# Two-layer residual graph kernel in raw Bass: masked cosine attention streamed by row blocks, with a resident uint8 adjacency reused for the second aggregation

A Trainium2 kernel in raw Bass, reviewed for correctness before it was run.

## The reference

~~~python
import numpy as np
import jax
import jax.numpy as jnp
def _softmax(x, axis=-1):
    return jax.nn.softmax(x, axis=axis)
def _gelu(x):
    return jax.nn.gelu(x, approximate=True)
def _silu(x):
    return jax.nn.silu(x)
def _sigmoid(x):
    return jax.nn.sigmoid(x)
def _layernorm(x, axis=-1, eps=1e-05):
    m = jnp.mean(x, axis=axis, keepdims=True)
    v = jnp.var(x, axis=axis, keepdims=True)
    return (x - m) / jnp.sqrt(v + eps)
def _scatter_add(tgt, idx, src, axis=0):
    return tgt.at[idx].add(src)
def _segment_sum(src, seg, n):
    return jax.ops.segment_sum(src, seg, n)
kernel_name = 'mk_adj_resnorm_d2_adj_r2_215f1f'
def setup_inputs(seed: int=0):
    np.random.seed(seed)
    _w = jnp.asarray
    def _rec_inputs():
        import jax
        import jax.numpy as jnp
        _gk = jax.random.key(seed)
        x = -0.000929 + 1 * jax.random.normal(jax.random.fold_in(_gk, 1), (4096, 128), jnp.float32)
        _w = (1.0 + jnp.arange(4096, dtype=jnp.float32)) ** (-0.5)
        _w = _w / _w.mean()
        _pij = jnp.clip(0.000488281 * _w[:, None] * _w[None, :], 0.0, 1.0)
        _a = jax.random.uniform(jax.random.fold_in(_gk, 2), (4096, 4096)) < _pij
        _a = jnp.logical_or(_a, jnp.eye(4096, dtype=bool))
        _af = _a.astype(jnp.float32)
        adj = _af
        return (x, adj)
    x, adj = _rec_inputs()
    def _L0_gnn_setup():
        import jax, jax.numpy as jnp
        import numpy as np
        N = 4096
        D = 128
        EDGE_P = 0.005
        key = jax.random.key(seed)
        kx, ka, kb = jax.random.split(key, 3)
        x = jax.random.normal(kx, (N, D), dtype=jnp.float32)
        adj = (jax.random.uniform(ka, (N, N)) < EDGE_P).astype(jnp.float32)
        adj = jnp.maximum(adj, jnp.eye(N, dtype=jnp.float32))
        beta = jax.random.uniform(kb, (1,), dtype=jnp.float32)
        return {'x': x, 'adj': adj, 'beta': beta}
    _L0_gnn_all = _L0_gnn_setup()
    _L0_gnn_in = {k: v for k, v in _L0_gnn_all.items() if k in ('beta',)}
    del _L0_gnn_all
    def _L1_gnn_setup():
        import jax, jax.numpy as jnp
        import numpy as np
        N = 5000
        IN_C = 128
        OUT_C = 128
        key = jax.random.key(seed)
        k1, k2, k3 = jax.random.split(key, 3)
        x = jax.random.normal(k1, (N, IN_C), dtype=jnp.float32)
        edge_index = jax.random.uniform(k2, (N, N), dtype=jnp.float32)
        limit = float(np.sqrt(6.0 / (IN_C + OUT_C)))
        weight = jax.random.uniform(k3, (IN_C, OUT_C), dtype=jnp.float32, minval=-limit, maxval=limit)
        return {'x': x, 'edge_index': edge_index, 'weight': weight}
    _L1_gnn_all = _L1_gnn_setup()
    _L1_gnn_in = {k: v for k, v in _L1_gnn_all.items() if k in ('weight',)}
    del _L1_gnn_all
    return {'x': x, 'adj': adj, 'L0_gnn_beta': _L0_gnn_in['beta'], 'L1_gnn_weight': _L1_gnn_in['weight']}
def reference(x, adj, L0_gnn_beta, L1_gnn_weight):
    import jax
    import jax.numpy as jnp
    def _L0_gnn_ref(x, adj, beta):
        import jax, jax.numpy as jnp
        import numpy as np
        N = 4096
        D = 128
        EDGE_P = 0.005
        norm2 = jnp.linalg.norm(x, axis=1, keepdims=True)
        cos = beta[0] * (x @ x.T) / (norm2 @ norm2.T + 1e-07)
        masked = cos + (1.0 - adj) * -1000000000.0
        P = jax.nn.softmax(masked, axis=1)
        return P @ x
    def _L1_gnn_ref(x, edge_index, weight):
        import jax, jax.numpy as jnp
        import numpy as np
        N = 5000
        IN_C = 128
        OUT_C = 128
        support = jnp.matmul(x, weight)
        output = jnp.matmul(edge_index, support)
        return output
    x = _layernorm(x + _L0_gnn_ref(x, adj, L0_gnn_beta), axis=-1)
    x = _layernorm(x + _L1_gnn_ref(x, adj, L1_gnn_weight), axis=-1)
    return x
_drawn_inputs = setup_inputs
def setup_inputs(seed=0):
    import zlib
    import numpy as np
    out = dict(_drawn_inputs(seed))
    spreads = {}
    factors = {}
    for name, (base, spread) in spreads.items():
        noise = np.random.default_rng([zlib.crc32(name.encode()), seed]).standard_normal(out[name].shape)
        drawn = base * np.exp(spread * noise) if base else spread * noise
        out[name] = jnp.asarray(drawn.astype(out[name].dtype))
    for name, factor in factors.items():
        out[name] = (out[name] * factor).astype(out[name].dtype)
    return out
~~~

## The kernel

A first version; none has passed the check yet.

The kernel computes both layers on one core. It normalises x into split fp16 rows, forms scores as three fp16 matmuls, applies the transposed adjacency as a mask after an exponential bounded by `-|beta|`, and accumulates numerator and denominator together through a ones column in `xaug`. Each finished block of 512 rows is layer-normed, stored and multiplied by the weight while the next block's scores run. The transposed adjacency stays in SBUF as uint8, so the second layer only widens it to bf16 through a four-slot ring shared by VectorE and ScalarE and multiplies it by the stored support, split into high and low fp16.

~~~python
from contextlib import ExitStack
import concourse.bass as bass
from concourse import mybir
F32 = mybir.dt.float32
F16 = mybir.dt.float16
BF16 = mybir.dt.bfloat16
U8 = mybir.dt.uint8
I32 = mybir.dt.int32
ALU = mybir.AluOpType
ACT = mybir.ActivationFunctionType
AX = mybir.AxisListType
RMAX = bass.bass_isa.ReduceOp.max
RADD = bass.bass_isa.ReduceOp.add
P = 128
EPS_LN = 1e-5
EPS_COS = 1e-7
def resnorm_graph_kernel(nc, x, adj, beta, weight, x1_dram, sup_dram, q_dram, out):
    N, D = x.shape
    BI = 512
    NB = N // BI
    IT = BI // P
    NT = N // P
    UT = 4
    NU = NT // UT
    WT = 2 * UT
    NW = NT // WT
    XC = 2 * D + 1
    ESC = 2.0 ** 15
    USC = 2.0 ** 15
    assert D == P and NB % 2 == 0 and NW > 1
    with ExitStack() as ctx:
        def sb(name, shape, dt):
            return ctx.enter_context(nc.sbuf_tensor(name, shape, dt))
        def sem(name):
            return ctx.enter_context(nc.semaphore(name))
        adjT = sb("adjT", [P, NB, NT, BI], U8)
        stage = sb("stage", [P, 2, IT, UT * P], F32)
        uT = sb("uT", [P, 2, N], F16)
        xaug = sb("xaug", [P, NT, XC], F16)
        E = sb("E", [P, UT, BI], F32)
        eh = sb("eh", [P, UT, BI], F16)
        el = sb("el", [P, UT, BI], F16)
        xres = sb("xres", [P, IT, D], F32)
        h = sb("h", [P, IT, D], F32)
        x1 = sb("x1", [P, IT, D], F32)
        x1T = sb("x1T", [P, IT * P], F32)
        sup32 = sb("sup32", [P, IT, D], F32)
        sup2 = sb("sup2", [P, IT, 2, D], F16)
        w_sb = sb("w_sb", [P, D], F32)
        ident = sb("ident", [P, P], F32)
        identb = sb("identb", [P, P], BF16)
        zeros = sb("zeros", [P, P], F16)
        n2 = sb("n2", [P, NT], F32)
        rn = sb("rn", [P, NT], F32)
        q = sb("q", [P, NT], F32)
        rnu = sb("rnu", [P, NT], F32)
        half_pow = sb("half_pow", [P, NT], F32)
        sc = sb("sc", [P, 16], F32)
        stats = sb("stats", [P, 8, 6], F32)
        mean = sb("mean", [P, 8], F32)
        tmp = sb("tmp", [P, 3, 8], F32)
        rstd = sb("rstd", [P, 8], F32)
        rden = sb("rden", [P, IT], F32)
        xfull = adjT[:, NB - 1, :, :].rearrange("p t i -> p (t i)").bitcast(F32).rearrange("p (t d) -> p t d", d=D)
        work = adjT[:, NB - 2, :, :].rearrange("p t i -> p (t i)").bitcast(F32).rearrange("p (t d) -> p t d", d=D)
        xsc = adjT[:, NB - 3, :, :].rearrange("p t i -> p (t i)").bitcast(F32).rearrange("p (t d) -> p t d", d=D)
        sup_all = uT[:, :, :].rearrange("p a (t d) -> p (a t) d", d=2 * D)
        adjb = E[:, :, :].rearrange("p a i -> p (a i)").bitcast(BF16).rearrange("p (s i) -> p s i", i=2 * BI)
        C_RMAX, C_QMAX, C_FRO, C_G0, C_G1, C_G2 = 0, 1, 2, 3, 4, 5
        C_PX, C_PF, C_XS, C_XI, C_SS, C_SI, C_B, C_BS, C_BB, C_T = 6, 7, 8, 9, 10, 11, 12, 13, 14, 15
        def col(c):
            return sc[:, c:c + 1]
        psum = ctx.enter_context(nc.psum_tensor("psum", [P, 8, 512], F32))
        S = [psum[:, b, :] for b in range(2)]
        T = [psum[:, 2 + b, :].bitcast(BF16).rearrange("p (t i) -> p t i", i=BI) for b in range(2)]
        O = [psum[:, 4 + b, :] for b in range(IT)]
        CB = [4, 0]
        x_in = sem("x_in")
        w_in = sem("w_in")
        beta_in = sem("beta_in")
        adj_in = [sem(f"adj_in{b}") for b in range(2)]
        xres_in = sem("xres_in")
        consts = sem("consts")
        pro = sem("pro")
        gp = sem("gp")
        uT_filled = sem("uT_filled")
        uT_hi = sem("uT_hi")
        uT_lo = sem("uT_lo")
        slot_filled = sem("slot_filled")
        slot_done = sem("slot_done")
        mask_filled = sem("mask_filled")
        mask_stored = sem("mask_stored")
        masked = sem("masked")
        hi_done = sem("hi_done")
        lo_done = sem("lo_done")
        pv_done = sem("pv_done")
        o_read = sem("o_read")
        chain = sem("chain")
        stats_done = sem("stats_done")
        rstd_done = sem("rstd_done")
        x1_done = sem("x1_done")
        x1_stored = sem("x1_stored")
        sup_hi = sem("sup_hi")
        sup_split = sem("sup_split")
        u_done = sem("u_done")
        sup_stored = sem("sup_stored")
        sup_in = sem("sup_in")
        adjb_v = sem("adjb_v")
        adjb_a = sem("adjb_a")
        agg_done = sem("agg_done")
        c_ready = sem("c_ready")
        c_read = sem("c_read")
        x1_in = [sem(f"x1_in{b}") for b in range(2)]
        y_done = sem("y_done")
        y_stored = sem("y_stored")
        adj_v = adj.rearrange("(b t p) (u c) -> b u p t c", p=P, t=IT, c=UT * P)
        x_v = x.rearrange("(b t p) d -> b p t d", p=P, t=IT)
        x1_v = x1_dram.rearrange("(b t p) d -> b p t d", p=P, t=IT)
        sup_v = sup_dram.rearrange("(b t p) d -> b p t d", p=P, t=IT)
        sup_l = sup_dram.rearrange("(t p) d -> p t d", p=P)
        out_v = out.rearrange("(b t p) d -> b p t d", p=P, t=IT)
        block = ctx.enter_context(nc.Block())
        def slots_before(b):
            return b * (NT + 2) - 2
        def slot_of(b, w, k):
            if isinstance(b, int) and b == 0:
                return w * WT + k
            if isinstance(w, int) and w == 0:
                return slots_before(b) + k + (1 if k >= UT + 2 else 0)
            return slots_before(b) + 2 + w * WT + k
        def bank_of(b, w, k):
            late = not (isinstance(b, int) and b == 0) and isinstance(w, int) and w == 0 and k >= UT + 2
            return (k + late) % 2
        def first(b, w):
            return isinstance(b, int) and b == 0 and isinstance(w, int) and w == 0
        @block.sync
        def _(sp):
            for c in range(4):
                s = slice(c * NT // 4, (c + 1) * NT // 4)
                sp.dma_start(xfull[:, s, :], x.rearrange("(t p) d -> p t d", p=P)[:, s, :]).then_inc(x_in, 16)
            sp.dma_start(w_sb[:, :], weight).then_inc(w_in, 16)
            sp.dma_start(col(C_B), beta.rearrange("(a b) -> a b", a=1).to_broadcast([P, 1])).then_inc(beta_in, 16)
            def load_unit(b, u, slot):
                sp.dma_start(stage[:, slot, :, :], adj_v[b, u, :, :, :]).then_inc(adj_in[slot], 16)
            def load_units(b, w):
                for s in range(2):
                    if not first(b, w):
                        sp.wait_ge(mask_filled, (b * NU + 2 * w + s - 1) * 2)
                    load_unit(b, 2 * w + s, s)
            def store_block(b):
                sp.wait_ge(x1_done, b + 1)
                sp.dma_start(x1_v[b], x1[:, :, :]).then_inc(x1_stored, 16)
                sp.wait_ge(sup_split, b + 1)
                sp.dma_start(sup_v[b], sup2[:, :, :, :].rearrange("p t a d -> p t (a d)")).then_inc(sup_stored, 16)
            def load_xres(b):
                sp.dma_start(xres[:, :, :], x_v[b]).then_inc(xres_in, 16)
            load_xres(0)
            load_units(0, 0)
            with sp.Fori(1, NW) as w:
                load_units(0, w)
            with sp.Fori(1, NB) as b:
                load_units(b, 0)
                load_units(b, 1)
                store_block(b - 1)
                load_xres(b)
                with sp.Fori(2, NW) as w:
                    load_units(b, w)
            store_block(NB - 1)
            sp.wait_ge(slot_filled, slots_before(NB))
            sp.wait_ge(sup_stored, 16 * NB)
            sp.dma_start(sup_all, sup_l).then_inc(sup_in, 16)
            sp.wait_ge(x1_stored, 16 * NB)
            for r in range(NB):
                if r >= 2:
                    sp.wait_ge(y_stored, 16 * (r - 1))
                sp.dma_start(stage[:, r % 2, :, 0:D], x1_v[r]).then_inc(x1_in[r % 2], 16)
                if r >= 1:
                    sp.wait_ge(y_done, r)
                    sp.dma_start(out_v[r - 1], stage[:, (r - 1) % 2, :, 2 * D:3 * D]).then_inc(y_stored, 16)
            sp.wait_ge(y_done, NB)
            sp.dma_start(out_v[NB - 1], stage[:, (NB - 1) % 2, :, 2 * D:3 * D]).then_inc(y_stored, 16)
            sp.wait_ge(y_stored, 16 * NB)
        @block.gpsimd
        def _(pool):
            nc.gpsimd.memset(ident[:, :], 0.0).then_inc(consts, 1)
            nc.gpsimd.memset(zeros[:, :], 0.0).then_inc(consts, 1)
            nc.gpsimd.memset(xaug[:, :, D:D + 1], 1.0).then_inc(consts, 1)
            nc.gpsimd.memset(half_pow[:, :], -0.5).then_inc(consts, 1)
            pool.wait_ge(consts, 4)
            nc.gpsimd.affine_select(out=ident[:, :], in_=ident[:, :], compare_op=ALU.not_equal, fill=1.0,
                                    base=0, pattern=[[-1, P]], channel_multiplier=1).then_inc(consts, 1)
            pool.wait_ge(consts, 5)
            nc.gpsimd.tensor_copy(identb[:, :], ident[:, :]).then_inc(consts, 1)
            pool.wait_ge(pro, 3)
            nc.gpsimd.tensor_tensor(rn[:, :], n2[:, :], half_pow[:, :], ALU.pow).then_inc(gp, 1)
            pool.wait_ge(pro, 7)
            nc.gpsimd.partition_all_reduce(sc[:, C_G0:C_G0 + 2], sc[:, C_RMAX:C_RMAX + 2], P, RMAX).then_inc(gp, 1)
            nc.gpsimd.partition_all_reduce(col(C_G2), col(C_FRO), P, RADD).then_inc(gp, 1)
            def rsqrt_rows(done, c):
                pool.wait_ge(stats_done, done)
                nc.gpsimd.tensor_tensor(rstd[:, c:c + IT], rstd[:, c:c + IT], half_pow[:, 0:IT],
                                        ALU.pow).then_inc(rstd_done, 1)
            with pool.Fori(1, NB + 1) as b:
                rsqrt_rows(b, 0)
            for r in range(NB):
                rsqrt_rows(NB + r + 1, IT * (r % 2))
        @block.scalar
        def _(act):
            for g in range(NT // 4):
                act.wait_ge(uT_filled, g + 1)
                nc.scalar.activation(uT[:, 0, g * 512:(g + 1) * 512], psum[:, g % 4, :], ACT.Copy).then_inc(uT_hi, 1)
            act.wait_ge(pro, 10)
            def exp_tile(b, w, k):
                c = slot_of(b, w, k)
                n = b * NT + w * WT + k
                act.wait_ge(slot_filled, c + 1)
                if not (first(b, w) and k < UT):
                    act.wait_ge(lo_done, n - UT + 1)
                nc.scalar.activation(E[:, k % UT, :], S[bank_of(b, w, k)], ACT.Exp,
                                     bias=col(C_BB), scale=col(C_BS)).then_inc(slot_done, 1)
            def store_masks(b, w, k):
                p = (b * NT + w * WT + k) // 2 if isinstance(b, int) and isinstance(w, int) else b * (NT // 2) + w * UT + k // 2
                act.wait_ge(mask_filled, p + 1)
                nc.scalar.activation(adjT[:, b, bass.ds(w * WT + k, 2), :], T[(k // 2) % 2], ACT.Copy).then_inc(mask_stored, 1)
            def rows_T(slot):
                act.wait_ge(slot_filled, slot + 1)
                nc.scalar.activation(x1T[:, :], S[0], ACT.Copy).then_inc(slot_done, 1)
            def sup_out(b, slot):
                act.wait_ge(slot_filled, slot + 1)
                if not isinstance(b, int) or b > 0:
                    act.wait_ge(sup_split, b)
                nc.scalar.activation(sup32[:, :, :].rearrange("p t d -> p (t d)"), S[1], ACT.Copy,
                                     scale=col(C_SS)).then_inc(slot_done, 1)
            def step(b, w):
                for k in range(0, WT, 2):
                    store_masks(b, w, k)
                    exp_tile(b, w, k)
                    exp_tile(b, w, k + 1)
            step(0, 0)
            with act.Fori(1, NW) as w:
                step(0, w)
            with act.Fori(1, NB) as b:
                for k in range(0, UT + 2, 2):
                    store_masks(b, 0, k)
                    exp_tile(b, 0, k)
                    exp_tile(b, 0, k + 1)
                rows_T(slots_before(b) + UT + 2)
                store_masks(b, 0, UT + 2)
                exp_tile(b, 0, UT + 2)
                exp_tile(b, 0, UT + 3)
                sup_out(b - 1, slots_before(b) + WT + 1)
                with act.Fori(1, NW) as w:
                    step(b, w)
            rows_T(slots_before(NB))
            sup_out(NB - 1, slots_before(NB) + 1)
            for r in range(NB // 2):
                with act.Fori(0, NT // 4) as g:
                    for s in (1, 3):
                        if r == 0:
                            act.wait_ge(lo_done, NB * NT)
                        m = r * NT + g * 4 + s
                        act.wait_ge(agg_done, m - 3 + 4)
                        nc.scalar.activation(adjb[:, s, :].rearrange("p (b i) -> p b i", i=BI),
                                             adjT[:, 2 * r:2 * r + 2, g * 4 + s, :], ACT.Copy).then_inc(adjb_a, 1)
        @block.vector
        def _(dve):
            dve.wait_ge(x_in, 64)
            nc.vector.tensor_tensor(work, xfull, xfull, ALU.mult).then_inc(pro, 1)
            dve.wait_ge(pro, 1)
            nc.vector.tensor_reduce(n2[:, :], work, op=ALU.add, axis=AX.X).then_inc(pro, 1)
            dve.wait_ge(pro, 2)
            nc.vector.tensor_scalar_max(n2[:, :], n2[:, :], 1e-36).then_inc(pro, 1)
            dve.wait_ge(gp, 1)
            nc.vector.reciprocal(q[:, :], rn[:, :]).then_inc(pro, 1)
            nc.vector.reduce_max(col(C_RMAX), rn[:, :], AX.X).then_inc(pro, 1)
            dve.wait_ge(pro, 4)
            nc.vector.reduce_max(col(C_QMAX), q[:, :], AX.X).then_inc(pro, 1)
            dve.wait_ge(w_in, 16)
            nc.vector.tensor_tensor_reduce(out=x1[:, 0, :], in0=w_sb[:, :], in1=w_sb[:, :], scale=1.0, scalar=0.0,
                                           op0=ALU.mult, op1=ALU.add, accum_out=col(C_FRO)).then_inc(pro, 1)
            nc.vector.tensor_scalar_mul(rnu[:, :], rn[:, :], USC).then_inc(pro, 1)
            dve.wait_ge(pro, 8)
            for t in range(NT):
                last = nc.vector.tensor_scalar_mul(work[:, t, :], xfull[:, t, :], rnu[:, t:t + 1])
                if t % 4 == 3:
                    last.then_inc(u_done, 1)
            dve.wait_ge(beta_in, 16)
            nc.vector.tensor_scalar_mul(col(C_BS), col(C_B), 1.0 / (USC * USC)).then_inc(pro, 1)
            nc.vector.tensor_scalar(col(C_BB), col(C_B), -1.0, col(C_B), ALU.mult, ALU.min).then_inc(pro, 1)
            dve.wait_ge(gp, 3)
            nc.vector.tensor_scalar(sc[:, C_PX:C_PX + 1].bitcast(I32), col(C_G1).bitcast(I32), 0x7F800000, None,
                                    ALU.bitwise_and).then_inc(pro, 1)
            nc.vector.tensor_scalar(sc[:, C_PF:C_PF + 1].bitcast(I32), col(C_G2).bitcast(I32), 0x7F800000, None,
                                    ALU.bitwise_and).then_inc(pro, 1)
            dve.wait_ge(pro, 12)
            nc.vector.reciprocal(col(C_XS), col(C_PX)).then_inc(pro, 1)
            nc.vector.tensor_scalar_mul(col(C_XI), col(C_PX), 2.0 ** -14).then_inc(pro, 1)
            dve.wait_ge(pro, 14)
            nc.vector.tensor_scalar(xsc, xfull, col(C_XS), 2.0 ** 14, ALU.mult, ALU.mult).then_inc(pro, 1)
            dve.wait_ge(pro, 15)
            nc.vector.tensor_copy(xaug[:, :, 0:D], xsc).then_inc(pro, 1)
            dve.wait_ge(pro, 16)
            nc.vector.tensor_tensor(xaug[:, :, D + 1:XC], xsc, xaug[:, :, 0:D], ALU.subtract).then_inc(pro, 1)
            nc.vector.tensor_scalar_max(col(C_T), col(C_PF), 1e-30).then_inc(pro, 1)
            dve.wait_ge(pro, 18)
            nc.vector.reciprocal(col(C_SS), col(C_T)).then_inc(pro, 1)
            nc.vector.tensor_scalar_mul(col(C_SI), col(C_T), 1.0).then_inc(pro, 1)
            for g in range(NT // 4):
                dve.wait_ge(uT_hi, g + 1)
                nc.vector.tensor_tensor(uT[:, 1, g * 512:(g + 1) * 512], psum[:, g % 4, :],
                                        uT[:, 0, g * 512:(g + 1) * 512], ALU.subtract).then_inc(uT_lo, 1)
            def mask_tile(b, w, k):
                n = b * NT + w * WT + k
                p = b * (NT // 2) + w * UT + k // 2
                dve.wait_ge(slot_done, slot_of(b, w, k) + 1)
                dve.wait_ge(mask_stored, p + 1)
                nc.vector.scalar_tensor_tensor(out=E[:, k % UT, :], in0=E[:, k % UT, :], scalar=ESC,
                                               in1=adjT[:, b, w * WT + k, :], op0=ALU.mult,
                                               op1=ALU.mult).then_inc(masked, 1)
            def split_hi(n, k, fresh=False):
                dve.wait_ge(masked, n + 1)
                if not fresh:
                    dve.wait_ge(pv_done, n - UT + 1)
                nc.vector.tensor_copy(eh[:, k % UT, :], E[:, k % UT, :]).then_inc(hi_done, 1)
            def split_lo(n, k):
                dve.wait_ge(hi_done, n + 1)
                nc.vector.tensor_tensor(el[:, k % UT, :], E[:, k % UT, :], eh[:, k % UT, :],
                                        ALU.subtract).then_inc(lo_done, 1)
            def step(b, w, ks=range(WT)):
                for k in ks:
                    n = b * NT + w * WT + k
                    mask_tile(b, w, k)
                    if not (first(b, w) and k == 0):
                        split_lo(n - 1, k - 1)
                    split_hi(n, k, first(b, w) and k < UT)
            def layer_stats(src, o, base):
                for t in range(IT):
                    last = nc.vector.bn_stats(stats[:, o + t, :], src(t))
                last.then_inc(chain, 1)
                dve.wait_ge(chain, base + 1)
                s_ = slice(o, o + IT)
                nc.vector.tensor_tensor(tmp[:, 0, s_], stats[:, s_, 1], stats[:, s_, 4], ALU.add)
                nc.vector.tensor_tensor(tmp[:, 1, s_], stats[:, s_, 1], stats[:, s_, 4], ALU.subtract)
                nc.vector.tensor_tensor(tmp[:, 2, s_], stats[:, s_, 2], stats[:, s_, 5], ALU.add).then_inc(chain, 1)
                dve.wait_ge(chain, base + 2)
                nc.vector.tensor_scalar(tmp[:, 2, s_], tmp[:, 2, s_], 1.0 / D, EPS_LN, ALU.mult, ALU.add)
                nc.vector.scalar_tensor_tensor(out=tmp[:, 1, s_], in0=tmp[:, 1, s_], scalar=0.25, in1=tmp[:, 1, s_],
                                               op0=ALU.mult, op1=ALU.mult)
                nc.vector.tensor_scalar_mul(mean[:, s_], tmp[:, 0, s_], 0.5).then_inc(chain, 1)
                dve.wait_ge(chain, base + 3)
                nc.vector.tensor_tensor(rstd[:, s_], tmp[:, 1, s_], tmp[:, 2, s_], ALU.add).then_inc(stats_done, 1)
            def normalise(dst, src, o, done):
                dve.wait_ge(rstd_done, done)
                for t in range(IT):
                    last = nc.vector.tensor_scalar(dst(t), src(t), mean[:, o + t:o + t + 1],
                                                   rstd[:, o + t:o + t + 1], ALU.subtract, ALU.mult)
                return last
            def norm_rows(b):
                if not isinstance(b, int) or b > 0:
                    dve.wait_ge(x1_stored, 16 * b)
                normalise(lambda t: x1[:, t, :], lambda t: h[:, t, :], 0, b + 1).then_inc(x1_done, 1)
            def split_sup(b, slot):
                dve.wait_ge(slot_done, slot + 1)
                if not isinstance(b, int) or b > 0:
                    dve.wait_ge(sup_stored, 16 * b)
                nc.vector.tensor_copy(sup2[:, :, 0, :], sup32[:, :, :]).then_inc(sup_hi, 1)
                dve.wait_ge(sup_hi, b + 1)
                nc.vector.tensor_tensor(sup2[:, :, 1, :], sup32[:, :, :], sup2[:, :, 0, :],
                                        ALU.subtract).then_inc(sup_split, 1)
            def rows(b):
                dve.wait_ge(pv_done, (b + 1) * NT)
                dve.wait_ge(xres_in, 16 * (b + 1))
                nc.vector.reciprocal(rden[:, :], psum[:, 4:4 + IT, D]).then_inc(chain, 1)
                dve.wait_ge(chain, 6 * b + 1)
                nc.vector.tensor_scalar_mul(rden[:, :], rden[:, :], col(C_XI)).then_inc(chain, 1)
                dve.wait_ge(chain, 6 * b + 2)
                for t in range(IT):
                    last = nc.vector.scalar_tensor_tensor(out=h[:, t, :], in0=O[t][:, D + 1:XC], scalar=rden[:, t:t + 1],
                                                          in1=xres[:, t, :], op0=ALU.mult, op1=ALU.add)
                last.then_inc(chain, 1)
                dve.wait_ge(chain, 6 * b + 3)
                for t in range(IT):
                    last = nc.vector.scalar_tensor_tensor(out=h[:, t, :], in0=O[t][:, 0:D], scalar=rden[:, t:t + 1],
                                                          in1=h[:, t, :], op0=ALU.mult, op1=ALU.add)
                last.then_inc(o_read, 1)
                dve.wait_ge(o_read, b + 1)
                layer_stats(lambda t: h[:, t, :], 0, 6 * b + 3)
            step(0, 0)
            with dve.Fori(1, NW) as w:
                step(0, w)
            with dve.Fori(1, NB) as b:
                step(b, 0, range(UT))
                rows(b - 1)
                step(b, 0, range(UT, UT + 1))
                norm_rows(b - 1)
                step(b, 0, range(UT + 1, WT))
                step(b, 1, range(1))
                split_sup(b - 1, slots_before(b) + WT + 1)
                step(b, 1, range(1, WT))
                with dve.Fori(2, NW) as w:
                    step(b, w)
            split_lo(NB * NT - 1, UT - 1)
            rows(NB - 1)
            norm_rows(NB - 1)
            split_sup(NB - 1, slots_before(NB) + 1)
            def widen(r):
                with dve.Fori(0, NT // 4) as g:
                    for s in (0, 2):
                        if r == 0:
                            dve.wait_ge(lo_done, NB * NT)
                            dve.wait_ge(hi_done, NB * NT)
                        m = r * NT + g * 4 + s
                        dve.wait_ge(agg_done, m - 3 + 4)
                        nc.vector.tensor_copy(adjb[:, s, :].rearrange("p (b i) -> p b i", i=BI),
                                              adjT[:, 2 * r:2 * r + 2, g * 4 + s, :]).then_inc(adjb_v, 1)
            def finish(r):
                half = (r // 2) % 2
                dve.wait_ge(c_ready, r // 2 + 1)
                dve.wait_ge(x1_in[r % 2], 16 * (r // 2 + 1))
                base = 6 * NB + 4 * r
                st = stage[:, r % 2, :, :]
                for part in range(2):
                    for t in range(IT):
                        i = (r % 2) * IT + t
                        c = psum[:, CB[half] + i // 2, (i % 2) * 256 + (1 - part) * D:(i % 2) * 256 + (2 - part) * D]
                        src = st[:, t, 0:D] if part == 0 else st[:, t, D:2 * D]
                        last = nc.vector.scalar_tensor_tensor(out=st[:, t, D:2 * D], in0=c, scalar=col(C_SI),
                                                              in1=src, op0=ALU.mult, op1=ALU.add)
                    if part == 0:
                        last.then_inc(chain, 1)
                        dve.wait_ge(chain, base + 1)
                last.then_inc(c_read, 1)
                dve.wait_ge(c_read, r + 1)
                o = IT * (r % 2)
                layer_stats(lambda t: st[:, t, D:2 * D], o, base + 1)
            def normalise_y(r):
                st = stage[:, r % 2, :, :]
                normalise(lambda t: st[:, t, 2 * D:3 * D], lambda t: st[:, t, D:2 * D], IT * (r % 2),
                          NB + r + 1).then_inc(y_done, 1)
            for r in range(NB // 2):
                widen(r)
                if r >= 1:
                    finish(2 * r - 2)
                    finish(2 * r - 1)
                    normalise_y(2 * r - 2)
                    normalise_y(2 * r - 1)
            finish(NB - 2)
            finish(NB - 1)
            normalise_y(NB - 2)
            normalise_y(NB - 1)
        @block.tensor
        def _(pe):
            pe.wait_ge(consts, 5)
            for g in range(NT // 4):
                pe.wait_ge(u_done, g + 1)
                if g >= 4:
                    pe.wait_ge(uT_lo, g - 3)
                for t in range(4):
                    last = nc.tensor.transpose(psum[:, g % 4, t * P:(t + 1) * P], work[:, 4 * g + t, :], ident[:, :])
                last.then_inc(uT_filled, 1)
            pe.wait_ge(uT_lo, NT // 4)
            pe.wait_ge(consts, 6)
            def masks(b, w, k):
                p = b * (NT // 2) + w * UT + k // 2
                s = k // UT
                if not (first(b, w) and k < 4):
                    pe.wait_ge(mask_stored, p - 1)
                if k % UT == 0:
                    pe.wait_ge(adj_in[s], (b * NW + w + 1) * 16)
                for kk in (k, k + 1):
                    for t in range(IT):
                        c = kk % UT
                        src = stage[:, s, t, c * P:(c + 1) * P].bitcast(BF16)[:, 1::2]
                        last = nc.tensor.transpose(T[(k // 2) % 2][:, kk % 2, t * P:(t + 1) * P], src, identb[:, :])
                last.then_inc(mask_filled, 1)
            def wait_slot(c):
                if not isinstance(c, int) or c >= 2:
                    pe.wait_ge(slot_done, c - 1)
            def scores(b, w, k):
                c = slot_of(b, w, k)
                wait_slot(c)
                j = (w * WT + k) * P
                i = b * BI
                o = S[bank_of(b, w, k)]
                hj, lj = uT[:, 0, bass.ds(j, P)], uT[:, 1, bass.ds(j, P)]
                hi, li = uT[:, 0, bass.ds(i, BI)], uT[:, 1, bass.ds(i, BI)]
                nc.tensor.matmul(o, hj, hi, start=True, stop=False)
                nc.tensor.matmul(o, hj, li, start=False, stop=False)
                nc.tensor.matmul(o, lj, hi, start=False, stop=True).then_inc(slot_filled, 1)
            def weigh(n, jt, k, stop=False):
                pe.wait_ge(lo_done, n + 1)
                for t in range(IT):
                    nc.tensor.matmul(O[t][:, 0:D + 1], el[:, k % UT, t * P:(t + 1) * P], xaug[:, jt, 0:D + 1],
                                     start=False, stop=False)
                    last = nc.tensor.matmul(O[t][:, 0:XC], eh[:, k % UT, t * P:(t + 1) * P], xaug[:, jt, :],
                                            start=False, stop=stop and k == UT - 1)
                last.then_inc(pv_done, 1)
            def clear():
                for t in range(IT):
                    nc.tensor.matmul(O[t][:, 0:XC], zeros[:, :], xaug[:, 0, :], start=True, stop=False)
            def step(b, w, weigh_first=True, ks=range(WT), stop=False):
                for k in ks:
                    if k % 2 == 0:
                        masks(b, w, k)
                    scores(b, w, k)
                    if weigh_first or k >= UT:
                        weigh(b * NT + w * WT + k - UT, (w * WT + k - UT) % NT if isinstance(w, int) else w * WT + k - UT,
                              k, stop)
            def rows_T(b, c, fourth):
                pe.wait_ge(x1_done, b + 1)
                wait_slot(c)
                for t in range(IT):
                    last = nc.tensor.transpose(S[0][:, t * P:(t + 1) * P], x1[:, t, :], ident[:, :])
                last.then_inc(slot_filled, 1)
            def sup(b, c):
                pe.wait_ge(slot_done, c)
                for t in range(IT):
                    last = nc.tensor.matmul(S[1][:, t * P:(t + 1) * P], x1T[:, t * P:(t + 1) * P], w_sb[:, :],
                                            start=True, stop=True)
                last.then_inc(slot_filled, 1)
            pe.wait_ge(pro, 17)
            pe.wait_ge(w_in, 16)
            step(0, 0, weigh_first=False, ks=range(UT))
            clear()
            step(0, 0, ks=range(UT, WT))
            with pe.Fori(1, NW) as w:
                step(0, w)
            with pe.Fori(1, NB) as b:
                step(b, 0, ks=range(UT), stop=True)
                pe.wait_ge(o_read, b)
                clear()
                step(b, 0, ks=range(UT, UT + 2))
                rows_T(b - 1, slots_before(b) + UT + 2, False)
                step(b, 0, ks=range(UT + 2, WT))
                sup(b - 1, slots_before(b) + WT + 1)
                with pe.Fori(1, NW) as w:
                    step(b, w)
            for k in range(UT):
                weigh(NB * NT - UT + k, NT - UT + k, k, stop=True)
            rows_T(NB - 1, slots_before(NB), False)
            sup(NB - 1, slots_before(NB) + 1)
            pe.wait_ge(sup_in, 16)
            for r in range(NB // 2):
                cb = CB[r % 2]
                if r == 0:
                    pe.wait_ge(o_read, NB)
                if r == 1:
                    pe.wait_ge(slot_done, slots_before(NB) + 2)
                if r >= 2:
                    pe.wait_ge(c_read, 2 * (r - 1))
                for i in range(4):
                    nc.tensor.matmul(psum[:, cb + i, :], zeros[:, :], sup_all[:, 0:2, :].rearrange("p a d -> p (a d)"),
                                     start=True, stop=False, skip_group_check=True)
                with pe.Fori(0, NT // 4) as g:
                    for s in range(4):
                        ready = adjb_v if s % 2 == 0 else adjb_a
                        pe.wait_ge(ready, r * (NT // 2) + g * 2 + s // 2 + 1)
                        for i in range(2 * IT):
                            last = nc.tensor.matmul(psum[:, cb + i // 2, (i % 2) * 256:(i % 2) * 256 + 256],
                                                    adjb[:, s, i * P:(i + 1) * P], sup_all[:, g * 4 + s, :],
                                                    start=False, stop=False, skip_group_check=True)
                        last.then_inc(agg_done, 1)
                for i in range(4):
                    last = nc.tensor.matmul(psum[:, cb + i, :], zeros[:, :], sup_all[:, 0:2, :].rearrange("p a d -> p (a d)"),
                                            start=False, stop=True, skip_group_check=True)
                last.then_inc(c_ready, 1)
def kernel(x, adj, L0_gnn_beta, L1_gnn_weight):
    import numpy as np
    import concourse.bacc as bacc
    from concourse.bass_utils import run_bass_kernel_spmd
    nc = bacc.Bacc("TRN2", target_bir_lowering=False, num_devices=1)
    N, D = x.shape
    arrays = {"in_x": x, "in_adj": adj, "in_beta": L0_gnn_beta, "in_weight": L1_gnn_weight}
    arrays = {k: np.ascontiguousarray(v) for k, v in arrays.items()}
    aps = [nc.dram_tensor(k, v.shape, mybir.dt.from_np(v.dtype), kind="ExternalInput").ap() for k, v in arrays.items()]
    x1_dram = nc.dram_tensor("x1_rows", (N, D), F32).ap()
    sup_dram = nc.dram_tensor("support_parts", (N, 2 * D), F16).ap()
    q_dram = nc.dram_tensor("norms", (1, N), F32).ap()
    out = nc.dram_tensor("out", (N, D), F32, kind="ExternalOutput").ap()
    resnorm_graph_kernel(nc, *aps, x1_dram, sup_dram, q_dram, out)
    return run_bass_kernel_spmd(nc, [arrays], core_ids=[0]).results[0]["out"]
~~~

## The check

The check is the build for the chip, then a run in the instruction-level simulator with its race detector on. The run must end, and the outputs must be finite and agree with the reference within bounds. The ways it can end:

A. it passes
B. a data race: two accesses to the same memory (SBUF, PSUM or DRAM) that nothing orders, a PSUM bank conflict among them
C. a semaphore race: a wait that different increments can meet, or an increment or clear that is not ordered with a wait and can change what the wait sees
D. deadlock or hang: instructions wait on each other for ever, whether the build finds the cycle, the simulator stops, or the run times out
E. NaN or inf turns up in an output or on the way
F. wrong values: finite, but they differ from the reference by more than the check allows
G. a read of memory that was never written or still holds another tile's data, or an access out of bounds
H. the build refuses the kernel: no space, an operand or instruction that the hardware rules do not allow, or a check of the builder such as low-precision accumulation
I. the chip stops the program with an error

## The review, before the run

Sizes: NB=8, NT=32, NW=4, UT=4, XC=257.

**Space.** SBUF comes to about 211.6 kB per partition, of which `adjT` is 131,072 bytes. The Trainium skill's SBUF page leaves about 208 KiB (212,992 bytes) usable, so it fits narrowly. PSUM uses exactly eight banks.

**Prologue.** The `pro` waits match their increments (rn after 3, all-reduce after 7, `xaug` after 17). `xfull`, `work` and `xsc` alias `adjT` blocks 7, 6 and 5. Their last reads precede ScalarE's mask stores through PE's waits on `pro` and `uT_lo`. Safe.

**Score slots.** `slots_before(b)` is 34b−2, which is even, and `bank_of` follows slot parity through the inserted `rows_T` and `sup` slots. PE and ScalarE visit slots in the same order. `wait_slot` asks for c−1, so slot c−2 has drained. Safe.

**Mask banks and stage.** PE waits for `mask_stored` ≥ p−1 before reusing a T bank. A stage reload waits for `(b * NU + 2 * w + s - 1) * 2` of `mask_filled`, exactly the previous unit in that slot. Each `adj_in` semaphore has one DMA in flight.

**E, eh, el.** Exp of tile n waits for `lo_done` ≥ n−3. The high split waits for `pv_done` ≥ n−3. PE's weigh of n−4 needs the low split done at mask step n−3, whose scores are already issued. No cycle.

**O banks.** `rows` waits for all 32 weighs of the block, and PE waits for `o_read` before `clear()`. The start flag is set only in `clear()`, so the halves do not clear one another. This agrees with the written-bit rule on the skill's PSUM page.

**Row tail.** `chain` advances six per block, then four per finish, matching the bases. `x1`, `sup32`, `sup2` and `xres` each have a wait before reuse. The DRAM read-backs wait for 128 on their store semaphores.

**Numerics.** `|xsc|` stays below 2^15, `uT` at about 2^15, and E at about 2^15 after `ESC`, all inside fp16. The combination of even and odd `bn_stats` is right. Taking bf16 from the odd halves of fp32 0/1 data is exact.

**Second-layer ring: the place that deserves the least trust.** `adjb` has four slots. VectorE fills 0 and 2, ScalarE fills 1 and 3, and PE consumes them in order, adding one to `agg_done` per tile. Refilling a slot for tile m needs tile m−4 consumed, which is `agg_done` ≥ m−3. The code waits for `agg_done, m - 3 + 4`, which is m+1. That offset would be right only if `agg_done` began at 4.

The only increment in the program is `last.then_inc(agg_done, 1)` inside PE's loop over s. The opening zero matmuls carry no increment, and the closing ones increment only `c_ready`.

Take r=0, g=0.
- VectorE, s=0: m=0, so it waits for `agg_done` ≥ 1 before the first `tensor_copy` into `adjb`.
- ScalarE, s=1: m=1, so it waits for `agg_done` ≥ 2.
- PE, s=0: it waits for `adjb_v` ≥ 0+0+0+1 = 1 before the first aggregation matmul. Only that blocked VectorE copy can supply it.

Nothing else raises either semaphore. PE waits on VectorE and VectorE waits on PE, with ScalarE behind them. `c_ready`, `y_done` and the output stores never follow, and SP stops at `y_done` ≥ 1. The cycle does not depend on data or timing.

**What could come earlier.** Three points could be refused before the ring is reached: bf16 `adjb` against fp16 `sup_all` in one matmul, `O` accumulation over 0:D+1 inside a 0:XC group without `skip_group_check`, and pow on GpSimd. None is forbidden by a rule at hand. No unordered pair turned up in the first layer.

A 1%, B 3%, C 1%, D 86%, E 1%, F 1%, G 1%, H 5%, I 1%.

Forecast: D.

## The result

The version deadlocked.

~~~text
DeadlockException: Deadlock detected!
simulate(): machine quiescent with 13 timeline(s) still parked — deadlock:
  core 0 I-202: parked on SemWait { wait: SyncWait { sync_type: semaphore, id: 138, ant_name: Some("y_done"), wait_mode: sem_ge_imm, wait_value: Some(1), wait_reg: None }, receive_overhead_ns: 0 }
  core 0 I-257: parked on SemWait { wait: SyncWait { sync_type: semaphore, id: 122, ant_name: Some("stats_done"), wait_mode: sem_ge_imm, wait_value: Some(9), wait_reg: None }, receive_overhead_ns: 35 }
  core 0 I-259: parked on DeviceAcquire { device: Engine { engine: Pool, component: WAIT_STAGE }, role: OTHER, parts: DeviceParts { mask: 65535, mode: 0 } }
  core 0 I-261: parked on DeviceAcquire { device: Engine { engine: Pool, component: WAIT_STAGE }, role: OTHER, parts: DeviceParts { mask: 65535, mode: 0 } }
  core 0 I-263: parked on DeviceAcquire { device: Engine { engine: Pool, component: WAIT_STAGE }, role: OTHER, parts: DeviceParts { mask: 65535, mode: 0 } }
  core 0 I-265: parked on DeviceAcquire { device: Engine { engine: Pool, component: WAIT_STAGE }, role: OTHER, parts: DeviceParts { mask: 65535, mode: 0 } }
  core 0 I-267: parked on DeviceAcquire { device: Engine { engine: Pool, component: WAIT_STAGE }, role: OTHER, parts: DeviceParts { mask: 65535, mode: 0 } }
  core 0 I-269: parked on DeviceAcquire { device: Engine { engine: Pool, component: WAIT_STAGE }, role: OTHER, parts: DeviceParts { mask: 65535, mode: 0 } }
  core 0 I-271: parked on DeviceAcquire { device: Engine { engine: Pool, component: WAIT_STAGE }, role: OTHER, parts: DeviceParts { mask: 65535, mode: 0 } }
  core 0 I-3428: parked on DeviceAcquire { device: Engine { engine: Pool, component: WAIT_STAGE }, role: OTHER, parts: DeviceParts { mask: 65535, mode: 0 } }
  core 0 I-3476: parked on SemWait { wait: SyncWait { sync_type: semaphore, id: 133, ant_name: Some("agg_done"), wait_mode: sem_ge_reg, wait_value: None, wait_reg: Some("Activation_tmp_640") }, receive_overhead_ns: 4 }
  core 0 I-3512: parked on SemWait { wait: SyncWait { sync_type: semaphore, id: 133, ant_name: Some("agg_done"), wait_mode: sem_ge_reg, wait_value: None, wait_reg: Some("DVE_tmp_1590") }, receive_overhead_ns: 11 }
  core 0 I-3585: parked on SemWait { wait: SyncWait { sync_type: semaphore, id: 131, ant_name: Some("adjb_v"), wait_mode: sem_ge_reg, wait_value: None, wait_reg: Some("PE_tmp_3079") }, receive_overhead_ns: 12 }
  Core 0: DVE waits for PE, PE waits for DVE.
  The program has branches, so an instruction said to be still to come may never run.
[cut]
~~~

## The repair

A later version passed the same check. Against the failing version:

~~~diff
--- before.py
+++ after.py
@@ -253,15 +253,17 @@
                     step(b, w)
             rows_T(slots_before(NB))
             sup_out(NB - 1, slots_before(NB) + 1)
+            def widen(r, g):
+                for s in (1, 3):
+                    if not (r == 0 and isinstance(g, int)):
+                        act.wait_ge(agg_done, r * NT + g * 4 + s - 3)
+                    nc.scalar.activation(adjb[:, s, :].rearrange("p (b i) -> p b i", i=BI),
+                                         adjT[:, 2 * r:2 * r + 2, g * 4 + s, :], ACT.Copy).then_inc(adjb_a, 1)
+            act.wait_ge(lo_done, NB * NT)
+            widen(0, 0)
             for r in range(NB // 2):
-                with act.Fori(0, NT // 4) as g:
-                    for s in (1, 3):
-                        if r == 0:
-                            act.wait_ge(lo_done, NB * NT)
-                        m = r * NT + g * 4 + s
-                        act.wait_ge(agg_done, m - 3 + 4)
-                        nc.scalar.activation(adjb[:, s, :].rearrange("p (b i) -> p b i", i=BI),
-                                             adjT[:, 2 * r:2 * r + 2, g * 4 + s, :], ACT.Copy).then_inc(adjb_a, 1)
+                with act.Fori(int(r == 0), NT // 4) as g:
+                    widen(r, g)
         @block.vector
         def _(dve):
             dve.wait_ge(x_in, 64)
@@ -403,16 +405,12 @@
             rows(NB - 1)
             norm_rows(NB - 1)
             split_sup(NB - 1, slots_before(NB) + 1)
-            def widen(r):
-                with dve.Fori(0, NT // 4) as g:
-                    for s in (0, 2):
-                        if r == 0:
-                            dve.wait_ge(lo_done, NB * NT)
-                            dve.wait_ge(hi_done, NB * NT)
-                        m = r * NT + g * 4 + s
-                        dve.wait_ge(agg_done, m - 3 + 4)
-                        nc.vector.tensor_copy(adjb[:, s, :].rearrange("p (b i) -> p b i", i=BI),
-                                              adjT[:, 2 * r:2 * r + 2, g * 4 + s, :]).then_inc(adjb_v, 1)
+            def widen(r, g):
+                for s in (0, 2):
+                    if not (r == 0 and isinstance(g, int)):
+                        dve.wait_ge(agg_done, r * NT + g * 4 + s - 3)
+                    nc.vector.tensor_copy(adjb[:, s, :].rearrange("p (b i) -> p b i", i=BI),
+                                          adjT[:, 2 * r:2 * r + 2, g * 4 + s, :]).then_inc(adjb_v, 1)
             def finish(r):
                 half = (r // 2) % 2
                 dve.wait_ge(c_ready, r // 2 + 1)
@@ -437,8 +435,12 @@
                 st = stage[:, r % 2, :, :]
                 normalise(lambda t: st[:, t, 2 * D:3 * D], lambda t: st[:, t, D:2 * D], IT * (r % 2),
                           NB + r + 1).then_inc(y_done, 1)
+            dve.wait_ge(lo_done, NB * NT)
+            dve.wait_ge(hi_done, NB * NT)
+            widen(0, 0)
             for r in range(NB // 2):
-                widen(r)
+                with dve.Fori(int(r == 0), NT // 4) as g:
+                    widen(r, g)
                 if r >= 1:
                     finish(2 * r - 2)
                     finish(2 * r - 1)
~~~

## Which parts matter

Each of these was run through the same check:

- only the part of the repair at lines 256 to 264 (from `for r in range(NB // 2):`) of the failing version: deadlocked, as before
- the repair without its part at lines 256 to 264 (from `for r in range(NB // 2):`) of the failing version: deadlocked, as before

## Why

**The ring.** `adjb` has four slots. VectorE writes slots 0 and 2, ScalarE writes slots 1 and 3, and TensorE reads all four in order. `agg_done` counts the tiles TensorE has consumed. Its only increment is `last.then_inc(agg_done, 1)`, after the eight matmuls of a tile.

Tile m reuses the slot of tile m−4. That slot is free once tiles 0 to m−4 are consumed, which is `agg_done` ≥ m−3. Both writers instead wait for `agg_done, m - 3 + 4`, that is m+1. That count is reached only when tile m itself has been consumed, so each copy waits for the matmuls that read it.

**Code order.**
- On VectorE, the first trip of `widen(0)` has m=0. `dve.wait_ge(agg_done, m - 3 + 4)` asks for 1 and stands before the `tensor_copy` that carries `.then_inc(adjb_v, 1)`.
- On TensorE, the first trip has r=0, g=0, s=0. `pe.wait_ge(ready, r * (NT // 2) + g * 2 + s // 2 + 1)` asks for `adjb_v` ≥ 1 and stands before the matmuls and the `agg_done` increment.

VectorE therefore waits for TensorE and TensorE for VectorE. ScalarE's first copy has m=1 and asks for `agg_done` ≥ 2. TensorE asks for `adjb_a` ≥ 1 before that tile's matmuls, so a second cycle of the same kind lies behind the first.

**The message.** It shows "DVE waits for PE, PE waits for DVE", with `agg_done` waits on DVE and Activation registers and an `adjb_v` wait on a PE register. The register values are not printed. The first trip follows from counting, since neither count can leave zero.

GpSimd is parked on `stats_done` with value 9, the first wait of its unrolled loop (`NB + r + 1` with r=0). Its eight row-block waits were met, so the first layer's statistics were complete. SP is parked on `y_done` with value 1. Both follow from the ring.

**The repair.** Both writers now wait for `r * NT + g * 4 + s - 3`, which is m−3. For the first group that would be −3 to 0, so `widen(0, 0)` is issued without a ring wait, and `Fori(int(r == 0), NT // 4)` starts at 1 for r=0. The first wait at r=1, g=0, s=0 is 29, which is tile 28 consumed. This is a cure: the count now matches slot reuse, and the version passed with the race detector on.

**Both halves are needed**, as the runs of parts decide.
- With only ScalarE's half, the run deadlocked. VectorE still asks for `agg_done` ≥ 1 before its first copy.
- Without ScalarE's half, the run deadlocked. By count, TensorE consumes tile 0 and `agg_done` reaches 1. TensorE then waits for `adjb_a` ≥ 1 while ScalarE waits for `agg_done` ≥ 2.

No parked list is printed for those two runs, so the places are counted, not shown.

**Lines that do not cure it.** The `lo_done` and `hi_done` waits protect `E`, which `adjb` overlays. They moved from every trip of r=0 to one place before the first copy. Their values did not change and they were not part of the cycle. No run tests the move alone. Splitting the body into `widen(r, g)` only makes the separate first group possible.

## On a chip

A chip would hang too: each engine has its own instruction stream and these semaphore waits can never be met. The Trainium skill's page "Debugging Trainium Hangs" names unsatisfiable semaphore waits as a usual cause of kernel hangs, ended by the execution timeout. The kernel was not run on a chip in anything shown.

## The review in hindsight

The review was right in letter and cause. The deciding step was to compute the wait from slot reuse ("`agg_done` ≥ m−3") and compare it with the code's m+1. It then searched for any other increment of `agg_done` that could supply the missing four. It found that the opening zero matmuls carry none and the closing ones raise only `c_ready`, and it set both streams side by side for r=0, g=0.

One statement is true but incomplete. "PE waits on VectorE and VectorE waits on PE, with ScalarE behind them" names ScalarE just as a follower. The review's own numbers (m=1, `agg_done` ≥ 2), with TensorE's wait for `adjb_a` ≥ 1 before that tile, show that ScalarE closes a cycle with TensorE by itself. The run that repaired VectorE alone still deadlocked.

The build doubts it listed, such as bf16 against fp16 operands and pow on GpSimd, are closed. The failing version reached the simulator, and the later version passed with those lines unchanged.

## What to carry to other kernels

For a ring of K slots with a consumed counter that starts at zero, the write of tile m must wait for at least m−K+1. A wait for m+1 asks for the consumption of the tile about to be written and, if nothing else raises the counter, can never be met. The first K tiles give values of zero or less and have nothing to wait for; the repair issues them as a separate first group without the wait. Adding K to the count matches slot reuse only if the counter really starts at K. When several engines fill one ring, check each engine's first wait by itself, because repairing one filler left the other's deadlock in place.
